# Buffer-release waits in the ScalarE loop that builds the scaled lane one-hots for the permutation matmuls

A Trainium2 kernel in raw Bass, reviewed for correctness before it was run.

## The reference

~~~python
import numpy as np
import jax
import jax.numpy as jnp
def _softmax(x, axis=-1):
    return jax.nn.softmax(x, axis=axis)
def _gelu(x):
    return jax.nn.gelu(x, approximate=True)
def _silu(x):
    return jax.nn.silu(x)
def _sigmoid(x):
    return jax.nn.sigmoid(x)
def _layernorm(x, axis=-1, eps=1e-05):
    m = jnp.mean(x, axis=axis, keepdims=True)
    v = jnp.var(x, axis=axis, keepdims=True)
    return (x - m) / jnp.sqrt(v + eps)
def _scatter_add(tgt, idx, src, axis=0):
    return tgt.at[idx].add(src)
def _segment_sum(src, seg, n):
    return jax.ops.segment_sum(src, seg, n)
kernel_name = 'mk_gnn_ffn_d1_gnn_r32_936020'
def setup_inputs(seed: int=0):
    np.random.seed(seed)
    _w = jnp.asarray
    def _rec_inputs():
        import jax
        import jax.numpy as jnp
        _gk = jax.random.key(seed)
        x = -0.0002117 + 1 * jax.random.normal(jax.random.fold_in(_gk, 1), (3125, 256), jnp.float32)
        _s = jax.random.randint(jax.random.fold_in(_gk, 2), (25000,), 0, 3125, jnp.int32)
        _d = jax.random.randint(jax.random.fold_in(_gk, 3), (25000,), 0, 3125, jnp.int32)
        _loop = jnp.arange(3125, dtype=jnp.int32)
        src = jnp.concatenate([_s, _d, _loop])
        dst = jnp.concatenate([_d, _s, _loop])
        _o = jnp.argsort(dst, stable=True)
        src = src[_o]
        dst = dst[_o]
        edge_weight = jax.random.uniform(jax.random.fold_in(_gk, 12), (53125,), jnp.float32, 0.0, 1)
        return (x, src, dst, edge_weight)
    x, src, dst, edge_weight = _rec_inputs()
    def _L0_gnn_setup():
        import jax, jax.numpy as jnp
        import numpy as np
        N_NODES = 3125
        N_EDGES = 100000
        IN_C = 256
        OUT_C = 256
        key = jax.random.key(seed)
        k1, k2, k3, k4, k5 = jax.random.split(key, 5)
        limit = float(np.sqrt(6.0 / (IN_C + OUT_C)))
        W = jax.random.uniform(k2, (IN_C, OUT_C), jnp.float32, -limit, limit)
        return {'x': jax.random.normal(k1, (N_NODES, IN_C), jnp.float32), 'W': W, 'bias': jnp.zeros((OUT_C,), jnp.float32), 'edge_row': jax.random.randint(k3, (N_EDGES,), 0, N_NODES, jnp.int32), 'edge_col': jax.random.randint(k4, (N_EDGES,), 0, N_NODES, jnp.int32), 'edge_val': jax.random.uniform(k5, (N_EDGES,), jnp.float32)}
    _L0_gnn_all = _L0_gnn_setup()
    _L0_gnn_in = {k: v for k, v in _L0_gnn_all.items() if k in ('W', 'bias')}
    del _L0_gnn_all
    def _L0_ffn_setup():
        import jax, jax.numpy as jnp
        import numpy as np
        B, N, D = (16, 128, 256)
        NUM_EXPERTS, TOP_K, HEADS = (4, 2, 4)
        N_EDGES = 32768
        LN_EPS = 1e-05
        def _layernorm(x, g, b):
            mu = x.mean(-1, keepdims=True)
            var = ((x - mu) ** 2).mean(-1, keepdims=True)
            return (x - mu) * jax.lax.rsqrt(var + LN_EPS) * g + b
        def _forward(x, edge_index, W_gat, att_src, att_dst, b_gat, ln_gamma, ln_beta, W1, b1, W2, b2):
            Bc, Nc, Dc = x.shape
            M = Bc * Nc
            x_flat = x.reshape(M, Dc)
            h = (x_flat @ W_gat).reshape(M, HEADS, NUM_EXPERTS)
            loops = jnp.arange(M, dtype=edge_index.dtype)
            src = jnp.concatenate([edge_index[0], loops])
            dst = jnp.concatenate([edge_index[1], loops])
            a_src = (h * att_src).sum(-1)
            a_dst = (h * att_dst).sum(-1)
            e = jax.nn.leaky_relu(a_src[src] + a_dst[dst], negative_slope=0.2)
            e_max = jax.ops.segment_max(e, dst, num_segments=M)
            ee = jnp.exp(e - e_max[dst])
            denom = jax.ops.segment_sum(ee, dst, num_segments=M)
            alpha = ee / (denom[dst] + 1e-16)
            msg = h[src] * alpha[:, :, None]
            agg = jax.ops.segment_sum(msg, dst, num_segments=M).reshape(M, HEADS * NUM_EXPERTS) + b_gat
            scores = _layernorm(agg, ln_gamma, ln_beta).reshape(M, HEADS, NUM_EXPERTS).mean(1)
            scores = scores.reshape(Bc, Nc, NUM_EXPERTS)
            topk_s, topk_i = jax.lax.top_k(scores, TOP_K)
            w = jax.nn.softmax(topk_s, axis=-1)
            out = jnp.zeros_like(x)
            for ei in range(NUM_EXPERTS):
                g = jnp.where(topk_i == ei, w, 0.0).sum(-1)
                hh = jax.nn.gelu(x @ W1[ei] + b1[ei], approximate=False)
                out = out + g[..., None] * (hh @ W2[ei] + b2[ei])
            return out
        key = jax.random.key(seed)
        ks = jax.random.split(key, 8)
        s = 0.05
        return {'x': jax.random.normal(ks[0], (B, N, D), jnp.float32), 'W_gat': jax.random.normal(ks[1], (D, HEADS * NUM_EXPERTS), jnp.float32) * s, 'att_src': jax.random.normal(ks[2], (HEADS, NUM_EXPERTS), jnp.float32) * s, 'att_dst': jax.random.normal(ks[3], (HEADS, NUM_EXPERTS), jnp.float32) * s, 'b_gat': jnp.zeros((HEADS * NUM_EXPERTS,), jnp.float32), 'ln_gamma': jnp.ones((HEADS * NUM_EXPERTS,), jnp.float32), 'ln_beta': jnp.zeros((HEADS * NUM_EXPERTS,), jnp.float32), 'W1': jax.random.normal(ks[4], (NUM_EXPERTS, D, 2 * D), jnp.float32) * s, 'b1': jnp.zeros((NUM_EXPERTS, 2 * D), jnp.float32), 'W2': jax.random.normal(ks[5], (NUM_EXPERTS, 2 * D, D), jnp.float32) * s, 'b2': jnp.zeros((NUM_EXPERTS, D), jnp.float32), 'edge_index': jax.random.randint(ks[6], (2, N_EDGES), 0, B * N, jnp.int32)}
    _L0_ffn_all = _L0_ffn_setup()
    _L0_ffn_in = {k: v for k, v in _L0_ffn_all.items() if k in ('W_gat', 'att_src', 'att_dst', 'b_gat', 'ln_gamma', 'ln_beta', 'W1', 'b1', 'W2', 'b2', 'edge_index')}
    del _L0_ffn_all
    return {'x': x, 'src': src, 'dst': dst, 'edge_weight': edge_weight, 'L0_gnn_W': _L0_gnn_in['W'], 'L0_gnn_bias': _L0_gnn_in['bias'], 'L0_ffn_W_gat': _L0_ffn_in['W_gat'], 'L0_ffn_att_src': _L0_ffn_in['att_src'], 'L0_ffn_att_dst': _L0_ffn_in['att_dst'], 'L0_ffn_b_gat': _L0_ffn_in['b_gat'], 'L0_ffn_ln_gamma': _L0_ffn_in['ln_gamma'], 'L0_ffn_ln_beta': _L0_ffn_in['ln_beta'], 'L0_ffn_W1': _L0_ffn_in['W1'], 'L0_ffn_b1': _L0_ffn_in['b1'], 'L0_ffn_W2': _L0_ffn_in['W2'], 'L0_ffn_b2': _L0_ffn_in['b2'], 'L0_ffn_edge_index': _L0_ffn_in['edge_index']}
def reference(x, src, dst, edge_weight, L0_gnn_W, L0_gnn_bias, L0_ffn_W_gat, L0_ffn_att_src, L0_ffn_att_dst, L0_ffn_b_gat, L0_ffn_ln_gamma, L0_ffn_ln_beta, L0_ffn_W1, L0_ffn_b1, L0_ffn_W2, L0_ffn_b2, L0_ffn_edge_index):
    import jax
    import jax.numpy as jnp
    def _L0_gnn_ref(x, W, bias, edge_row, edge_col, edge_val):
        import jax, jax.numpy as jnp
        import numpy as np
        N_NODES = 3125
        N_EDGES = 100000
        IN_C = 256
        OUT_C = 256
        h = x @ W
        msgs = h[edge_col] * edge_val[:, None]
        agg = jax.ops.segment_sum(msgs, edge_row, num_segments=N_NODES)
        return agg + bias
    def _L0_ffn_ref(x, W_gat, att_src, att_dst, b_gat, ln_gamma, ln_beta, W1, b1, W2, b2, edge_index):
        import jax, jax.numpy as jnp
        import numpy as np
        B, N, D = (16, 128, 256)
        NUM_EXPERTS, TOP_K, HEADS = (4, 2, 4)
        N_EDGES = 32768
        LN_EPS = 1e-05
        def _layernorm(x, g, b):
            mu = x.mean(-1, keepdims=True)
            var = ((x - mu) ** 2).mean(-1, keepdims=True)
            return (x - mu) * jax.lax.rsqrt(var + LN_EPS) * g + b
        def _forward(x, edge_index, W_gat, att_src, att_dst, b_gat, ln_gamma, ln_beta, W1, b1, W2, b2):
            Bc, Nc, Dc = x.shape
            M = Bc * Nc
            x_flat = x.reshape(M, Dc)
            h = (x_flat @ W_gat).reshape(M, HEADS, NUM_EXPERTS)
            loops = jnp.arange(M, dtype=edge_index.dtype)
            src = jnp.concatenate([edge_index[0], loops])
            dst = jnp.concatenate([edge_index[1], loops])
            a_src = (h * att_src).sum(-1)
            a_dst = (h * att_dst).sum(-1)
            e = jax.nn.leaky_relu(a_src[src] + a_dst[dst], negative_slope=0.2)
            e_max = jax.ops.segment_max(e, dst, num_segments=M)
            ee = jnp.exp(e - e_max[dst])
            denom = jax.ops.segment_sum(ee, dst, num_segments=M)
            alpha = ee / (denom[dst] + 1e-16)
            msg = h[src] * alpha[:, :, None]
            agg = jax.ops.segment_sum(msg, dst, num_segments=M).reshape(M, HEADS * NUM_EXPERTS) + b_gat
            scores = _layernorm(agg, ln_gamma, ln_beta).reshape(M, HEADS, NUM_EXPERTS).mean(1)
            scores = scores.reshape(Bc, Nc, NUM_EXPERTS)
            topk_s, topk_i = jax.lax.top_k(scores, TOP_K)
            w = jax.nn.softmax(topk_s, axis=-1)
            out = jnp.zeros_like(x)
            for ei in range(NUM_EXPERTS):
                g = jnp.where(topk_i == ei, w, 0.0).sum(-1)
                hh = jax.nn.gelu(x @ W1[ei] + b1[ei], approximate=False)
                out = out + g[..., None] * (hh @ W2[ei] + b2[ei])
            return out
        return _forward(x, edge_index, W_gat, att_src, att_dst, b_gat, ln_gamma, ln_beta, W1, b1, W2, b2)
    x = x + _L0_gnn_ref(_layernorm(x, axis=-1), L0_gnn_W, L0_gnn_bias, src, dst, edge_weight)
    x = x + _L0_ffn_ref(_layernorm(x, axis=-1)[None], L0_ffn_W_gat, L0_ffn_att_src, L0_ffn_att_dst, L0_ffn_b_gat, L0_ffn_ln_gamma, L0_ffn_ln_beta, L0_ffn_W1, L0_ffn_b1, L0_ffn_W2, L0_ffn_b2, L0_ffn_edge_index)[0]
    return x
_drawn_inputs = setup_inputs
def setup_inputs(seed=0):
    import zlib
    import numpy as np
    out = dict(_drawn_inputs(seed))
    spreads = {'L0_gnn_bias': (0.0, 0.1),
     'L0_ffn_b_gat': (0.0, 0.1),
     'L0_ffn_ln_gamma': (1.0, 0.2),
     'L0_ffn_ln_beta': (0.0, 0.1),
     'L0_ffn_b1': (0.0, 0.388),
     'L0_ffn_b2': (0.0, 0.294)}
    factors = {'L0_ffn_att_src': 3.552, 'L0_ffn_att_dst': 4.674}
    for name, (base, spread) in spreads.items():
        noise = np.random.default_rng([zlib.crc32(name.encode()), seed]).standard_normal(out[name].shape)
        drawn = base * np.exp(spread * noise) if base else spread * noise
        out[name] = jnp.asarray(drawn.astype(out[name].dtype))
    for name, factor in factors.items():
        out[name] = (out[name] * factor).astype(out[name].dtype)
    return out
~~~

## The kernel before

This version passed the check below.

Parts that the change does not touch are left out, as marked.

~~~python
import concourse.bass as bass
from concourse import mybir
from contextlib import ExitStack
P = 128
class Steps:
    def __init__(self, engine, sem):
        self.engine, self.sem, self.value, self.offset = engine, sem, 0, 0
    def mark(self, instruction):
        self.value += 1
        instruction.then_inc(self.sem, 1)
    def wait(self):
        self.engine.wait_ge(self.sem, self.value + self.offset)
    def done(self, instruction):
        self.mark(instruction)
        self.wait()
    def enter(self, index, per_turn):
        self.begun, self.per_turn, self.offset = self.value, per_turn, index * per_turn
    def leave(self, turns):
        assert self.value == self.begun + self.per_turn, self.value - self.begun
        self.value, self.offset = self.begun + turns * self.per_turn, 0
def gnn_moe_kernel(nc, x, src, dst, edge_weight, W, bias, W_gat, att_src, att_dst, b_gat,
                   ln_gamma, ln_beta, W1, b1, W2, b2, edge_index, out):
    F32, I32, F16, BF16 = mybir.dt.float32, mybir.dt.int32, mybir.dt.float16, mybir.dt.bfloat16
    ALU, ACT, AX = mybir.AluOpType, mybir.ActivationFunctionType, mybir.AxisListType.X
    ds = bass.ds
    N, D = x.shape
    KD = D // P
    NT = -(-N // P)
    N_LAST = N - (NT - 1) * P
    NP_ = NT * P
    E1 = src.shape[0]
    HALF = 13
    G = 2 * HALF
    NG = -(-E1 // (P * G))
    C1 = NG * G
    E1_LAST = E1 - (P - 1) * C1
    U = 8
    K1 = -(-((P * C1 + (P - 1) * NT) // P) // U) * U
    L = -(-(P * G + 2 * (P - 1) * NT) // P // 2) * 2
    EX, _, HID = W1.shape
    KH = HID // P
    HEADS = att_src.shape[0]
    CH = HEADS * EX
    ROW = CH + 2 * HEADS
# ... lines 45 to 50 left out
    CG = -(-C2T // NG)
    SUB = 4
    SUBS = U2 // SUB
    LOOPS = -(-NT // U2)
    COUNT_TURNS = 3
    RANK_0 = COUNT_TURNS
    PLACE_TURN = RANK_0 + T2
    MOVE_0 = PLACE_TURN + 1
    MARK_0 = MOVE_0 + T2
    SLOTS = 6
    C2G = -(-C2 // SLOTS) * SLOTS
    NS = CH + HEADS
# ... lines 63 to 66 left out
    LN_EPS = 1e-5
    BIG = 1e30
    MIDDLE = float(NP_ // 2)
    NO_CHUNK = 4096.0
    BLK = 512
    TB = BLK // P
    NBLK = NT // TB
    assert NT == NBLK * TB + 1 and NP_ // 2 <= 2048
    ctx = ExitStack()
    with ctx:
        def sb(name, shape, dt=F32):
            return ctx.enter_context(nc.sbuf_tensor(name, shape, dt))
        def sem(name):
            return ctx.enter_context(nc.semaphore(name))
        h_dram = nc.dram_tensor("h_rows", [NP_, D], F32, kind="Internal").ap()
        gat_dram = nc.dram_tensor("gat_rows", [NP_, ROW], F32, kind="Internal").ap()
        sums_dram = nc.dram_tensor("gat_sums", [P * C2, NS], F32, kind="Internal").ap()
        rows_dram = nc.dram_tensor("gat_key_rows", [C2T, 2, P], F16, kind="Internal").ap()
        y_dram = nc.dram_tensor("expert_rows", [NP_, EX, D], F32, kind="Internal").ap()
# ... lines 86 to 91 left out
        REGION = max(4 * K1 + 9 * C1, (4 * HEADS + 3) * C2)
# ... lines 93 to 125 left out
        TK = C2T // 3
        key_rows, _ = part(big_w, n_, [3, 2 * P], F16)
        key_rows = key_rows.rearrange("p b (v e) -> p b v e", v=2)[0:TK, :, :, :]
        VS, _ = part(big_w, 0, [C2, NS])
        h_ff, _ = part(big_h, 0, [2, KH, BLK])
        olane1, _ = part(big_h, 0, [2, HALF, P])
        GT, _ = part(big_g, 0, [C2G, ROW])
        ochunk, n_ = part(big_g, 0, [2, HALF, L])
        pay_oh, n_ = part(big_g, n_, [2, HALF, 2 * L])
        PT, _ = part(big_g, 0, [C2T + 1, NT])
# ... lines 136 to 230 left out
        bank = [ctx.enter_context(nc.psum_tensor(f"bank{i}", [P, 512], F32)) for i in range(8)]
        AGG = 4
        def agg_bank(u):
            return bank[(0, 1, 4, 5)[u % AGG]][:, 0:D]
        names = """ld_src ld_dst ld_wt ld_x ld_w ld_keys ld_ffw pads_set consts dve_step pool_step
# ... lines 236 to 241 left out
            keys_T keys_T_copied key_rows_sent olT_squares olT_ready ranked r_mm r_used
            lanes_ready lane_squares lane_hots perm_ready perm_scaled perm_used perm_mm perm_taken
            table_ready table_sent gat_free gat_idx_copied gat_idx_read
            up_mm up_free down_mm down_taken y_ready
# ... lines 246 to 248 left out
        S = {n: sem(n) for n in names}
# ... lines 250 to 307 left out
            with sp.Fori(0, NBLK) as i:
                for e in range(EX):
                    store_y(i * TB, TB, e, i * EX + (e + 1))
            for e in range(EX):
                store_y(NBLK * TB, 1, e, NBLK * EX + e + 1)
            sp.wait_ge(S["sums_ready"], 1)
            sp.dma_start(sums_dram.rearrange("(p c) s -> p (c s)", p=P), VS.rearrange("p c s -> p (c s)")).then_inc(S["sums_sent"], 16)
            for s in range(2):
                sp.wait_ge(y_stored[s], 16 * (EX // 2) * (NBLK + 1))
            sp.wait_ge(S["down_mm"], 2 * TB + EX * (NBLK * TB + 1))
            for t in range(NT):
                if t >= 3:
                    sp.wait_ge(S["y_used"], t - 2)
                sp.dma_start(y_in[:, t % 3, :, :], y_dram[t * P:(t + 1) * P, :, :]).then_inc(y_loaded[t % 3], 16)
                if t >= 3:
                    sp.wait_ge(S["out_ready"], t - 2)
                    sp.dma_start(out[(t - 3) * P:(t - 2) * P, :], xs[:, t - 3, :]).then_inc(S["out_sent"], 16)
            for t in range(NT - 3, NT):
                sp.wait_ge(S["out_ready"], t + 1)
                rows = P if t < NT - 1 else N_LAST
                sp.dma_start(out[t * P:t * P + rows, :], xs[0:rows, t, :]).then_inc(S["out_sent"], 16)
            sp.wait_ge(S["out_sent"], 16 * NT)
        @block.gpsimd
        def _(pool):
            steps = Steps(pool, S["pool_step"])
            steps.mark(pool.memset(xs[:, NT - 1, :], 0.0))
            for v in (src1, dst1, payload[:, 0, :]):
                steps.mark(pool.memset(v, 0))
            steps.wait()
            pool.nop().then_inc(S["pads_set"], 1)
            steps.mark(pool.memset(ident[:, :], 0.0))
            steps.mark(pool.memset(ones[:, :], 1.0))
            steps.mark(pool.memset(tri[:, :], 1.0))
            steps.mark(pool.memset(first_g[:, :, :], 1.0))
            steps.mark(pool.memset(zero_row[:, :], 0.0))
            steps.mark(pool.memset(eps_c[:, :], LN_EPS))
            for v, pattern, cm in ((iota16[:, :], [[1, 512]], 0), (iota_k[:, :], [[1, K1]], 0), (iota_p[:, :], [[0, 1]], 1)):
                steps.mark(pool.iota(v, pattern=pattern, base=0, channel_multiplier=cm, allow_small_or_imprecise_dtypes=True))
            steps.wait()
            steps.mark(pool.memset(first_g[:, :, 0:1], 0.0))
            steps.mark(pool.affine_select(out=ident[:, :], in_=ident[:, :], compare_op=ALU.not_equal, fill=1.0, base=0,
                                          pattern=[[-1, P]], channel_multiplier=1))
            steps.mark(pool.affine_select(out=tri[:, :], in_=tri[:, :], compare_op=ALU.is_gt, fill=0.0, base=0,
                                          pattern=[[1, P]], channel_multiplier=-1))
            steps.mark(pool.iota(key2[:, 0:NT], pattern=[[P, NT]], base=0, channel_multiplier=1))
            steps.mark(pool.iota(src2[:, 0:NT], pattern=[[P, NT]], base=0, channel_multiplier=1))
            steps.wait()
            steps.done(pool.memset(tri16[:, :], 1.0))
            steps.done(pool.affine_select(out=tri16[:, :], in_=tri16[:, :], compare_op=ALU.is_gt, fill=0.0, base=0,
                                          pattern=[[-1, P]], channel_multiplier=1))
            pool.nop().then_inc(S["consts"], 1)
            pool.wait_ge(S["ranks_done"], 1)
            pool.wait_ge(S["ld_keys"], 32)
            steps.mark(pool.memset(lo2, -1.0))
            steps.mark(pool.memset(hi2, -1.0))
            steps.mark(pool.memset(val2, 0.0))
            steps.wait()
            steps.mark(pool.tensor_copy(lo2[:, 0:C2], key2[:, :]))
            steps.mark(pool.memset(keyc2[:, :], 0.0))
            steps.mark(pool.tensor_copy(hi2[:, 0:C2], key_tile))
            steps.mark(pool.tensor_scalar(val2[:, 0:C2], src2[:, :], MIDDLE, None, ALU.subtract))
            steps.wait()
            steps.done(pool.tensor_scalar(keyc2[:, 0:C2], hi2[:, 0:C2], float(P), MIDDLE, ALU.mult, ALU.subtract))
            steps.mark(pool.tensor_tensor(keyc2[:, 0:C2], keyc2[:, 0:C2], lo2[:, 0:C2], ALU.add))
            steps.mark(pool.memset(val2[:, C2T:C2T + NT], 1.0))
            steps.wait()
            pool.nop().then_inc(S["keys_ready"], 1)
            for t in range(NT):
                steps.mark(pool.tensor_scalar(OH[:, :, t], hi2, float(t), None, ALU.is_equal))
            steps.wait()
            pool.nop().then_inc(S["tile_hots_ready"], 1)
            with pool.Fori(0, NG) as g:
                pool.wait_ge(S["hots_used"], g * 2 + 1)
                steps.enter(g, 1)
                steps.done(pool.tensor_copy(lane_now[:, :], lane1[:, ds(g * G, HALF)]))
                steps.leave(NG)
                pool.nop(nofuse=True)
                for c in range(HALF):
                    last = pool.tensor_scalar(olane1[:, 0, c, :], iota_k[:, 0:P], lane_now[:, c:c + 1], None, ALU.is_equal)
                last.then_inc(S["lane_hots_ready"], 1)
            pool.wait_ge(S["edges_ready"], 1)
            for u in range(T5):
                pool.wait_ge(h_sent[u], 16 * (NT // T5))
            def gather_turn(turn, side, slots, rows, numbers, table, free, copied, landed):
                pool.tensor_copy(idx_turn[:, side, 0:slots], numbers[:, ds(turn * slots, slots)]).then_inc(copied, 1)
                pool.wait_ge(copied, turn + 1)
                for u in range(slots):
                    pool.wait_ge(free, turn * slots + (u + 1))
                    pool.nop(nofuse=True)
                    pool.indirect_dma_start(rows[:, u, :], None, table,
                                            bass.IndirectOffsetOnAxis(ap=idx_turn[:, side, u:u + 1], axis=0)).then_inc(landed[u], 16)
            def gather_all(turns, *how):
                with pool.Fori(0, turns // 2) as i:
                    gather_turn(i * 2, 0, *how)
                    gather_turn(i * 2 + 1, 1, *how)
                for turn in range(turns // 2 * 2, turns):
                    gather_turn(turn, 0, *how)
            gather_all(K1 // U, U, msgs, idx_s, h_dram, S["slots_free"], S["idx_copied"], gathered)
            pool.wait_ge(S["slots_free"], U + K1)
            pool.wait_ge(S["perm_taken"], 1)
            pool.wait_ge(S["table_sent"], 16)
            gather_all(C2G // SLOTS, SLOTS, gat_slot, src_sorted, gat_dram, S["gat_free"], S["gat_idx_copied"], gat_in)
            pool.wait_ge(S["sums_sent"], 16)
            for t in range(NT):
                pool.indirect_dma_start(node_sums[:, t, :], None, sums_dram,
                                        bass.IndirectOffsetOnAxis(ap=endpos[:, t:t + 1], axis=0)).then_inc(sums_in, 16)
        def ln_act(act, which):
            out_rows = (lambda i, u: h_out[:, u, :]) if which == "a" else (lambda i, u: GT[:, ds(i * T5 + u, 1), 0:CH])
            def copy(i, u):
                act.wait_ge(S[f"xn_T_{which}"], T5 + i * T5 + (u + 1))
                act.wait_ge(S[f"proj_mm_{which}"], i * T5 + (u + 1))
                if which == "b":
                    act.wait_ge(S["xT_done"], i * T5 + (u + 1))
                view = bank[u][:, 0:D].rearrange("p (k n) -> p k n", k=KD)
                nc.scalar.activation(xnT[:, u, :, :], view, ACT.Copy).then_inc(S[f"xnT_copied_{which}"], 1)
            def take(i, u, first):
                act.wait_ge(S[f"proj_mm_{which}"], T5 + i * T5 + (u + 1))
                if which == "a" and not first:
                    act.wait_ge(h_sent[u], i * 16)
                width = D if which == "a" else CH
                nc.scalar.activation(out_rows(i, u), bank[5 + u % 3][:, 0:width], ACT.Copy).then_inc(S[f"proj_taken_{which}"], 1)
            def turn(i, first=False):
                for u in range(T5 + 1):
                    if u < T5:
                        copy(i, u)
                    if u:
                        take(i, u - 1, first)
            turn(0, True)
            with act.Fori(1, NT // T5) as i:
                turn(i)
        @block.scalar
        def _(act):
            act.nop().then_inc(S["xnT_copied_a"], T5)
            act.nop().then_inc(S["xnT_copied_b"], T5)
            act.nop().then_inc(S["proj_taken_a"], 2)
            act.nop().then_inc(S["proj_taken_b"], 2)
            act.nop().then_inc(S["group_copied"], 2)
            act.nop().then_inc(S["cnt_copied"], 1)
            act.nop().then_inc(S["up_free"], KH)
            act.nop().then_inc(S["down_taken"], TB)
            act.wait_ge(S["var_a"], 1)
            nc.scalar.activation(rstd[:, 1, :], rstd[:, 0, :], ACT.Sqrt).then_inc(S["std_a"], 1)
            ln_act(act, "a")
            for n in range(6):
                act.wait_ge(S["keys_T"], n + 1)
                nc.scalar.activation(key_rows[:, n // 2, n % 2, :], bank[n][0:TK, 0:P], ACT.Copy).then_inc(S["keys_T_copied"], 1)
            act.wait_ge(S["keys_ready"], 1)
            def group_leaves(g, side):
                act.wait_ge(S["hots_used"], g * 2 + 4)
                act.wait_ge(S["group_T_mm"], g + 1)
                nc.scalar.activation(group_sb[:, :, :], bank[3 + side][:, 0:2 * L].rearrange("p (v l) -> p v l", v=2),
                                     ACT.Copy).then_inc(S["group_copied"], 1)
            def counts_leave(g):
                act.wait_ge(S["cnt_mm"], g + 2)
                nc.scalar.activation(CT[:, ds(g * CG, CG), :], bank[0][:, 0:CG * NT].rearrange("p (u t) -> p u t", u=CG),
                                     ACT.Copy).then_inc(S["cnt_copied"], 1)
            def group_T_leaves(g):
                act.wait_ge(S["group_T_mm"], g + 2)
                act.wait_ge(S["moved_mm"], g + 2)
                nc.scalar.activation(group_T[:, :, :], bank[5][0:L, 0:2 * P].rearrange("p (v l) -> p v l", v=2),
                                     ACT.Copy).then_inc(S["group_T_copied"], 1)
            def squares(g, columns):
                for u in columns:
                    last = nc.scalar.activation(ol1[:, u, :], iota16[:, 0:P], ACT.Square, scale=-1.0, bias=lo2[:, ds(g * CG + u, 1)])
                last.then_inc(S["squares_ready"], 1)
            def sort_turn(g, side, first=False):
                if not first:
                    group_leaves(g - 1, 1 - side)
                    counts_leave(g - 1)
                squares(g, range(CG // 2))
                if not first:
                    group_T_leaves(g - 1)
                squares(g, range(CG // 2, CG))
                act.wait_ge(S["squares_ready"], g * 2 + 2)
                nc.scalar.activation(ol1, ol1, ACT.Relu, scale=-2.0, bias=ones[:, 0:1]).then_inc(S["ol_ready"], 1)
            sort_turn(0, 0, True)
            sort_turn(1, 1)
            with act.Fori(1, NG // 2) as i:
                for side in range(2):
                    sort_turn(i * 2 + side, side)
            group_leaves(NG - 1, 1)
            counts_leave(NG - 1)
            group_T_leaves(NG - 1)
            def row_hots(i, side, first):
                k = i * 2 + side
                act.wait_ge(rows_landed[side], i * 16 + 16)
                if not first:
                    act.wait_ge(S["r_mm"], k - 1)
                nc.scalar.activation(olT[side], rows2[:, side, :, 0, :], ACT.Square, scale=-1.0, bias=iota_p[:, 0:1]).then_inc(S["olT_squares"], 1)
                act.wait_ge(S["olT_squares"], k + 1)
                nc.scalar.activation(olT[side], olT[side], ACT.Relu, scale=-2.0, bias=ones[:, 0:1]).then_inc(S["olT_ready"], 1)
            for u in range(T5):
                act.wait_ge(h_sent[u], 16 * (NT // T5))
            for side in range(2):
                row_hots(0, side, True)
            with act.Fori(1, T2 // 2) as i:
                for side in range(2):
                    row_hots(i, side, False)
            act.wait_ge(S["lanes_ready"], 1)
            with act.Fori(0, T2 + LOOPS) as i:
                act.wait_ge(S["perm_used"], i * SUBS + SUBS)
                for u in range(U2):
                    last = nc.scalar.activation(olane2[:, u, :], iota16[:, 0:P], ACT.Square, scale=-1.0, bias=lane2[:, ds(i * U2 + u, 1)])
                last.then_inc(S["lane_squares"], 1)
                act.wait_ge(S["lane_squares"], i + 1)
                nc.scalar.activation(olane2, olane2, ACT.Relu, scale=-2.0, bias=ones[:, 0:1]).then_inc(S["lane_hots"], 1)
                act.wait_ge(S["lane_hots"], i + 1)
                for q in range(SUBS):
                    for u in range(q * SUB, (q + 1) * SUB):
                        last = nc.scalar.activation(oval2[:, u, :], olane2[:, u, :], ACT.Copy, scale=val2[:, ds(i * U2 + u, 1)])
                    last.then_inc(S["perm_scaled"], 1)
            act.wait_ge(S["var_b"], 1)
            nc.scalar.activation(rstd[:, 1, :], rstd[:, 0, :], ACT.Sqrt).then_inc(S["std_b"], 1)
            ln_act(act, "b")
            def hidden(tokens, e, up_before, down_before):
                act.wait_ge(S["down_mm"], 2 * TB + down_before)
                for j in range(KH):
                    act.wait_ge(S["up_mm"], up_before + (j + 1))
                    nc.scalar.activation(h_ff[:, e % 2, j, 0:tokens], bank[j][:, 0:tokens], ACT.Gelu,
                                         bias=b1_sb[:, e, j:j + 1]).then_inc(S["up_free"], 1)
            def rows(tiles, e, down_before, stored_before):
                if stored_before is not None:
                    act.wait_ge(y_stored[e % 2], stored_before)
                for t in range(tiles):
                    act.wait_ge(S["down_mm"], 2 * TB + down_before + (t + 1))
                    nc.scalar.activation(y_sb[:, e % 2, t, :], bank[4 + t][:, 0:D], ACT.Copy).then_inc(S["down_taken"], 1)
                act.wait_ge(S["down_taken"], TB + down_before + tiles)
                act.nop().then_inc(S["y_ready"], 1)
            def block_act(i, first):
                for e in range(EX + 1):
                    if e < EX:
                        hidden(BLK, e, (i * EX + e) * KH, (i * EX + (e - 1)) * TB)
                    if e:
                        stored = None if first and e - 1 < 2 else (i * (EX // 2) + (e - 1) // 2) * 16
                        rows(TB, e - 1, (i * EX + (e - 1)) * TB, stored)
            act.wait_ge(S["ld_w"], 16 * (8 + EX + 1))
            block_act(0, True)
            with act.Fori(1, NBLK) as i:
                block_act(i, False)
            all_before = NBLK * EX * TB
            for e in range(EX + 1):
                if e < EX:
                    hidden(P, e, (NBLK * EX + e) * KH, all_before - TB if e == 0 else all_before + e - 1)
                if e:
                    rows(1, e - 1, all_before + e - 1, (NBLK * (EX // 2) + (e - 1) // 2) * 16)
            act.wait_ge(S["exp_in"], 1)
            nc.scalar.activation(e_e[:, :, :], e_e[:, :, :], ACT.Exp).then_inc(S["exp_out"], 1)
            act.wait_ge(S["var_c"], 1)
            nc.scalar.activation(pair[:, 1, :], pair[:, 0, :], ACT.Sqrt).then_inc(S["std_c"], 1)
            act.wait_ge(S["wexp_in"], 1)
            nc.scalar.activation(gate[:, :, :], gate[:, :, :], ACT.Exp).then_inc(S["wexp_out"], 1)
        def ln_pe(pe, which):
            rhs = w_sb if which == "a" else wgat_sb
            width = D if which == "a" else CH
            def transpose(i, u):
                pe.wait_ge(S[f"xn_ready_{which}"], i * T5 + (u + 1))
                pe.wait_ge(S[f"xnT_copied_{which}"], i * T5 + (u + 1))
                for k in range(KD):
                    last = nc.tensor.transpose(bank[u][:, k * P:(k + 1) * P], xn[:, u, k * P:(k + 1) * P], ident[:, :])
                last.then_inc(S[f"xn_T_{which}"], 1)
            def project(i, u):
                pe.wait_ge(S[f"xnT_copied_{which}"], T5 + i * T5 + (u + 1))
                pe.wait_ge(S[f"proj_taken_{which}"], i * T5 + (u + 1))
                for k in range(KD):
                    last = nc.tensor.matmul(bank[5 + u % 3][:, 0:width], xnT[:, u, k, :], rhs[:, k, :],
                                            start=(k == 0), stop=(k == KD - 1))
                last.then_inc(S[f"proj_mm_{which}"], 1)
            with pe.Fori(0, NT // T5) as i:
                for u in range(T5 + 1):
                    if u < T5:
                        transpose(i, u)
                    if u:
                        project(i, u - 1)
            pe.wait_ge(S[f"proj_taken_{which}"], 2 + NT)
        @block.tensor
        def _(pe):
            pe.nop().then_inc(S["xn_T_a"], T5)
            pe.nop().then_inc(S["xn_T_b"], T5)
            pe.nop().then_inc(S["proj_mm_a"], T5)
            pe.nop().then_inc(S["proj_mm_b"], T5)
            pe.nop().then_inc(S["hots_used"], 2)
            pe.nop().then_inc(S["moved_mm"], 2)
            pe.nop().then_inc(S["group_T_mm"], 1)
            pe.nop().then_inc(S["slots_free"], U)
            pe.nop().then_inc(S["cnt_mm"], 1)
            pe.nop().then_inc(S["perm_used"], SUBS)
            pe.nop().then_inc(S["down_mm"], 2 * TB)
            pe.wait_ge(S["consts"], 1)
            pe.wait_ge(S["counts_ready"], 1)
            flat = cnt[0][:, :, :].rearrange("p b g -> p (b g)")
            nc.tensor.matmul(bank[0][:, 0:NT * NG], tri[:, :], flat, start=True, stop=True)
            nc.tensor.matmul(bank[1][:, 0:NT * NG], ones[:, :], flat, start=True, stop=True).then_inc(S["counts_mm"], 1)
            pe.wait_ge(S["ends_ready"], 1)
            nc.tensor.matmul(bank[2][0:NT, 0:1], bucket[0:1, 3, :], ones[0:1, 0:1], start=True, stop=True).then_inc(S["ends_mm"], 1)
            pe.wait_ge(S["geq_ready"], 1)
            nc.tensor.matmul(bank[3][0:1, 0:K1], ones[0:NT, 0:1], geq, start=True, stop=True).then_inc(S["geq_mm"], 1)
            pe.wait_ge(S["ld_w"], 16 * (8 + EX + 1))
            ln_pe(pe, "a")
            pe.wait_ge(S["keys_ready"], 1)
            for n in range(6):
                nc.tensor.transpose(bank[n][0:TK, 0:P], (lo2, keyc2)[n % 2][:, n // 2 * TK:(n // 2 + 1) * TK], ident[:, :]).then_inc(S["keys_T"], 1)
            for v in range(2):
                nc.tensor.matmul(bank[6 + v][:, 0:K1], zero_row[:, 0:P], zero_row[:, :], start=True, stop=False)
            pe.wait_ge(S["tile_hots_ready"], 1)
            pe.wait_ge(S["keys_T_copied"], 6)
            def sum_half(g, side, half):
                if half == 0:
                    pe.wait_ge(S["group_copied"], g + 1)
                    pe.wait_ge(S["lane_hots_ready"], g + 1)
                pe.wait_ge(S["hots_ready"], g * 2 + (half + 1))
                for c in range(HALF):
                    last = nc.tensor.matmul(bank[3 + side][:, 0:2 * L], olane1[:, half, c, :], pay_oh[:, half, c, :],
                                            start=(half == 0 and c == 0), stop=(half == 1 and c == HALF - 1))
                last.then_inc(S["hots_used"], 1)
            def transpose_group(g):
                pe.wait_ge(S["group_copied"], g + 3)
                for v in range(2):
                    last = nc.tensor.transpose(bank[5][0:L, v * P:(v + 1) * P], group_sb[:, v, :], ident[:, :])
                last.then_inc(S["group_T_mm"], 1)
            def move_group(g, side):
                pe.wait_ge(S["group_T_copied"], g + 1)
                pe.wait_ge(S["ogc_ready"], g + 1)
                for v in range(2):
                    last = nc.tensor.matmul(bank[6 + v][:, 0:K1], group_T[:, v, :], ogc[:, side, :], start=False, stop=False)
                last.then_inc(S["moved_mm"], 1)
            def sort_turn(g, side, first=False):
                sum_half(g, side, 0)
                if not first:
                    transpose_group(g - 1)
                sum_half(g, side, 1)
                if not first:
                    move_group(g - 1, 1 - side)
                pe.wait_ge(S["ol_ready"], g + 1)
                pe.wait_ge(S["cnt_copied"], g + 1)
                for u in range(CG):
                    last = nc.tensor.matmul(bank[0][:, u * NT:(u + 1) * NT], ol1[:, u, :],
                                            OH[:, ds(g * CG + u, 1), :].rearrange("p a t -> p (a t)"), start=True, stop=True)
                last.then_inc(S["cnt_mm"], 1)
            sort_turn(0, 0, True)
            sort_turn(1, 1)
            with pe.Fori(1, NG // 2) as i:
                for side in range(2):
                    sort_turn(i * 2 + side, side)
            transpose_group(NG - 1)
            move_group(NG - 1, 1)
            for v in range(2):
                last = nc.tensor.matmul(bank[6 + v][:, 0:K1], zero_row[:, 0:P], zero_row[:, :], start=False, stop=True)
            last.then_inc(S["moved_all"], 1)
            def sum_chunk(turn, u):
                pe.wait_ge(S["onehot_ready"], turn * U + (u + 1))
                pe.wait_ge(S["agg_free"], turn * U + (u + 1))
                pe.wait_ge(gathered[u], turn * 16 + 16)
                nc.tensor.matmul(agg_bank(u), S1[:, u, :], msgs[:, u, :], start=True, stop=True).then_inc(S["slots_free"], 1)
            def move(k, q, into):
                pe.wait_ge(S["perm_scaled"], k * SUBS + (q + 1))
                pe.wait_ge(S["perm_ready"], k * SUBS + (q + 1))
                for u in range(q * SUB, (q + 1) * SUB):
                    last = nc.tensor.matmul(into[:, 0:C2], oval2[:, u, :], ocol[:, u, :], start=False, stop=False)
                last.then_inc(S["perm_used"], 1)
            pe.wait_ge(S["cnt_copied"], NG + 1)
            for u in range(U):
                sum_chunk(0, u)
            pe.wait_ge(S["tot2_ready"], 1)
            nc.tensor.matmul(bank[2][:, 0:NT], tri[:, :], bucket[:, 0, :], start=True, stop=True)
            nc.tensor.matmul(bank[3][:, 0:NT], ones[:, :], bucket[:, 0, :], start=True, stop=True).then_inc(S["base2_mm"], 1)
            with pe.Fori(1, COUNT_TURNS) as i:
                for u in range(U):
                    sum_chunk(i, u)
            pe.wait_ge(S["places_ready"], 1)
            def rank_turn(i, side):
                k = i * 2 + side
                for u in range(U):
                    sum_chunk(k + RANK_0, u)
                    if u == 0:
                        pe.wait_ge(S["olT_ready"], k + 1)
                        pe.wait_ge(S["r_used"], k + 1)
                        for c in range(U2):
                            last = nc.tensor.matmul(bank[6 + side][:, c * NT:(c + 1) * NT], olT[side][:, c, :],
                                                    PT[:, ds(k * U2 + c, 1), :].rearrange("p a t -> p (a t)"), start=True, stop=True)
                        last.then_inc(S["r_mm"], 1)
            with pe.Fori(0, T2 // 2) as i:
                for side in range(2):
                    rank_turn(i, side)
            for b in range(2):
                nc.tensor.matmul(bank[2 + b][:, 0:C2], zero_row[:, 0:P], zero_row[:, 0:C2], start=True, stop=False)
            for u in range(U):
                sum_chunk(PLACE_TURN, u)
            def move_turn(k, into):
                for u in range(U):
                    sum_chunk(k + MOVE_0, u)
                    if u in (3, 5, 7):
                        move(k, (u - 3) // 2, into)
            with pe.Fori(0, T2) as i:
                move_turn(i, bank[2])
            with pe.Fori(T2, T2 + LOOPS) as i:
                move_turn(i, bank[3])
            for b in range(2):
                last = nc.tensor.matmul(bank[2 + b][:, 0:C2], zero_row[:, 0:P], zero_row[:, 0:C2], start=False, stop=True)
            last.then_inc(S["perm_mm"], 1)
            pe.wait_ge(S["agg_free"], K1 + AGG)
            pe.wait_ge(S["perm_taken"], 1)
            ln_pe(pe, "b")
            def up(tokens, e, off, up_before):
                for j in range(KH):
                    pe.wait_ge(S["up_free"], up_before + (j + 1))
                    for k in range(KD):
                        last = nc.tensor.matmul(bank[j][:, 0:tokens], W1_sb[:, k, e, j * P:(j + 1) * P],
                                                xT[:, k, ds(off, tokens)], start=(k == 0), stop=(k == KD - 1))
                    last.then_inc(S["up_mm"], 1)
# ... lines 717 to 753 left out
        def _(dve):
            steps = Steps(dve, S["dve_step"])
            V = nc.vector
# ... lines 757 to 1019 left out
            def move_hots(k, q):
                dve.wait_ge(S["perm_used"], k * SUBS + (q + 1))
                for u in range(q * SUB, (q + 1) * SUB):
                    last = V.tensor_scalar(ocol[:, u, :], iota16[:, 0:C2], col2[:, ds(k * U2 + u, 1)], None, ALU.is_equal)
# ... lines 1024 to 1180 left out
_NAMES = ["x", "src", "dst", "edge_weight", "L0_gnn_W", "L0_gnn_bias", "L0_ffn_W_gat", "L0_ffn_att_src", "L0_ffn_att_dst",
          "L0_ffn_b_gat", "L0_ffn_ln_gamma", "L0_ffn_ln_beta", "L0_ffn_W1", "L0_ffn_b1", "L0_ffn_W2", "L0_ffn_b2",
          "L0_ffn_edge_index"]
def kernel(**inputs):
# ... lines 1185 to 1190 left out
    for name in _NAMES:
        a = _np.ascontiguousarray(inputs[name])
        arrays[f"in_{name}"] = a
        args.append(nc.dram_tensor(f"in_{name}", a.shape, _mybir.dt.from_np(a.dtype), kind="ExternalInput").ap())
    shape = inputs["x"].shape
    args.append(nc.dram_tensor("out_rows", shape, _mybir.dt.float32, kind="ExternalOutput").ap())
# ... lines 1197 to 1199 left out
~~~

## The change

The ScalarE loop builds lane one-hots in `olane2`, scales them by `val2` into `oval2`, and hands `oval2` to TensorE in sub-batches. Until now each trip began only after TensorE had finished every permutation matmul of the previous trip. The change lets the Square and Relu passes of the next trip run while those matmuls are still going. ScalarE now holds back only the copy into each sub-batch of `oval2`, until TensorE has released that sub-batch.

~~~diff
--- before.py
+++ after.py
@@ -504,16 +504,16 @@
                 for side in range(2):
                     row_hots(i, side, False)
             act.wait_ge(S["lanes_ready"], 1)
             with act.Fori(0, T2 + LOOPS) as i:
-                act.wait_ge(S["perm_used"], i * SUBS + SUBS)
                 for u in range(U2):
                     last = nc.scalar.activation(olane2[:, u, :], iota16[:, 0:P], ACT.Square, scale=-1.0, bias=lane2[:, ds(i * U2 + u, 1)])
                 last.then_inc(S["lane_squares"], 1)
                 act.wait_ge(S["lane_squares"], i + 1)
                 nc.scalar.activation(olane2, olane2, ACT.Relu, scale=-2.0, bias=ones[:, 0:1]).then_inc(S["lane_hots"], 1)
                 act.wait_ge(S["lane_hots"], i + 1)
                 for q in range(SUBS):
+                    act.wait_ge(S["perm_used"], i * SUBS + (q + 1))
                     for u in range(q * SUB, (q + 1) * SUB):
                         last = nc.scalar.activation(oval2[:, u, :], olane2[:, u, :], ACT.Copy, scale=val2[:, ds(i * U2 + u, 1)])
                     last.then_inc(S["perm_scaled"], 1)
             act.wait_ge(S["var_b"], 1)
~~~

## The check

The check is the build for the chip, then a run in the instruction-level simulator with its race detector on. The run must end, and the outputs must be finite and agree with the reference within bounds. The ways it can end:

A. it passes
B. a data race: two accesses to the same memory (SBUF, PSUM or DRAM) that nothing orders, a PSUM bank conflict among them
C. a semaphore race: a wait that different increments can meet, or an increment or clear that is not ordered with a wait and can change what the wait sees
D. deadlock or hang: instructions wait on each other for ever, whether the build finds the cycle, the simulator stops, or the run times out
E. NaN or inf turns up in an output or on the way
F. wrong values: finite, but they differ from the reference by more than the check allows
G. a read of memory that was never written or still holds another tile's data, or an access out of bounds
H. the build refuses the kernel: no space, an operand or instruction that the hardware rules do not allow, or a check of the builder such as low-precision accumulation
I. the chip stops the program with an error

## The review, before the run

**Sizes.** TensorE calls `move` at `u in (3, 5, 7)` with `(u - 3) // 2`, so there are three sub-batches. That gives SUBS = 3, SUB = 4 and U2 = 12. NT is 25, so LOOPS is 3.

**`oval2`, ScalarE writes against TensorE reads.** This is the buffer the wait must protect.
- TensorE preloads `perm_used` with SUBS = 3, and each `move(k, q)` adds one.
- When `move(i-1, q)` completes, the count is 3 + 3(i-1) + q + 1 = 3i + q + 1.
- The new wait is `act.wait_ge(S["perm_used"], i * SUBS + (q + 1))`, which is exactly that number.
- For i = 1, q = 0 the wait is 4, met by `move(0, 0)`. For i = 0 the waits are 1, 2 and 3, all met by the preload, as the old wait of 3 was.
- The last trip, i = T2+2, asks for at most 3(T2+3). TensorE reaches that after trip T2+1.
- DVE already uses the same formula in `move_hots` for `ocol`, the other operand of these matmuls.

**`oval2`, ScalarE to TensorE.** `perm_scaled` still rises three times per trip, on the last copy of each sub-batch. `move` still waits for `k * SUBS + (q + 1)`. Safe.

**`olane2`, write-after-write and read-after-write.**
- Its accesses in the shown code are all on ScalarE: the Squares, the in-place Relu and the Copies. TensorE reads `oval2` and `ocol`, never `olane2`.
- Relu waits on `lane_squares` at i + 1, and the copies wait on `lane_hots` at i + 1.
- The next trip's Squares overwrite what Relu wrote, and ScalarE has already waited for that Relu.

**`olane2`, write-after-read.** This place deserves the least trust.
- The Copies of trip i-1 read `olane2`; the Squares of trip i write it.
- Previously the full `perm_used` wait closed this through TensorE, since a finished `move` implies finished copies.
- Now no semaphore shows that the copies of trip i-1 completed. The last copies wait only for moves of trip i-2. Only ScalarE's program order remains.
- The Trainium skill's PSUM page describes a strict FIFO queue for ScalarE and VectorE. The same-engine hazard that the VectorE page reports is a later read seeing stale data after an unfinished write.
- Here the order is reversed. The read of an earlier instruction precedes the write of a later one in an in-order pipeline.
- The distance is also large: from the Copy of slot u in trip i-1 to the Square of the same slot lie eleven other ScalarE instructions.
- The detector could still demand a completion wait for this order. The visible code has no other uncovered write-after-read on ScalarE to prove it does not.

**Semaphore race.** `perm_used` is raised only by TensorE, by the preload and then in program order. `lane_squares`, `lane_hots` and `perm_scaled` keep one producer and unchanged counts. Safe.

**Deadlock.** ScalarE (i, q) needs `move(i-1, q)`. That move needs `perm_scaled` from trip i-1, already issued, and `perm_ready` from DVE, whose `perm_used` wait also points one trip back. There is no cycle, and no wait is later than before.

**Entry and exit of the loop.** At trip 0 the old wait never blocked, so whatever earlier buffers share space with `olane2` or `oval2` is no less protected. After the loop, the next ScalarE wait is `var_b`, untouched. The storage declarations are not shown; `olane2` and `oval2` are taken as disjoint.

**Inputs.** `lane2` is final after `lanes_ready`, and `val2` and `ones` were set earlier. Running the Squares earlier reads nothing newer than trip 0 already required.

**Build rules.** A register-valued wait ahead of an activation with a `ds(...)` scalar existed before (`lane_hots` ahead of the Copy). Back-to-back waits exist in `group_T_leaves`.

**Numerics.** The operations, operands and accumulation order are the same.

A 0.63, B 0.29, C 0.01, D 0.02, E 0.01, F 0.02, G 0.01, H 0.01, I 0.00

Forecast: A

## The result

The version failed with a data race.

~~~text
RaceCondition: Single-core race (core 0)
WRITE(big_t) without proper synchronization with prior op READ(big_t) which is Activation instruction #471, but this WRITE is only synchronized with Activation instructions through #470.
Prior Instruction I-1507 : ACT Activation out=[dt.float16@big_t_set+4908:[[12800, 128], [1, 128]]] in=[dt.float16@big_t_set+3372:[[12800, 128], [1, 128]], 0, dt.float32@region_set:R[Activation_tmp_1505][[5504, 128], [1, 1]], 0] func=ActivationFunctionType.Copy 
Current Instruction I-1413 : ACT Activation out=[dt.float16@big_t_set+3372:[[12800, 128], [1, 128]]] in=[dt.float16@iota16_set:[[512, 128], [1, 128]], dt.float32@region_set:R[Activation_tmp_1411][[5504, 128], [1, 1]], -1, 0] func=ActivationFunctionType.Square 
~~~

## The repair

A later version passed the same check. Against the failing version:

~~~diff
--- before.py
+++ after.py
@@ -437,18 +437,19 @@
                 turn(i)
         @block.scalar
         def _(act):
             act.nop().then_inc(S["xnT_copied_a"], T5)
             act.nop().then_inc(S["xnT_copied_b"], T5)
             act.nop().then_inc(S["proj_taken_a"], 2)
             act.nop().then_inc(S["proj_taken_b"], 2)
             act.nop().then_inc(S["group_copied"], 2)
             act.nop().then_inc(S["cnt_copied"], 1)
+            act.nop().then_inc(S["perm_scaled"], 1)
             act.nop().then_inc(S["up_free"], KH)
             act.nop().then_inc(S["down_taken"], TB)
             act.wait_ge(S["var_a"], 1)
             nc.scalar.activation(rstd[:, 1, :], rstd[:, 0, :], ACT.Sqrt).then_inc(S["std_a"], 1)
             ln_act(act, "a")
             for n in range(6):
                 act.wait_ge(S["keys_T"], n + 1)
                 nc.scalar.activation(key_rows[:, n // 2, n % 2, :], bank[n][0:TK, 0:P], ACT.Copy).then_inc(S["keys_T_copied"], 1)
             act.wait_ge(S["keys_ready"], 1)
@@ -499,18 +500,19 @@
             for u in range(T5):
                 act.wait_ge(h_sent[u], 16 * (NT // T5))
             for side in range(2):
                 row_hots(0, side, True)
             with act.Fori(1, T2 // 2) as i:
                 for side in range(2):
                     row_hots(i, side, False)
             act.wait_ge(S["lanes_ready"], 1)
             with act.Fori(0, T2 + LOOPS) as i:
+                act.wait_ge(S["perm_scaled"], i * SUBS + 1)
                 for u in range(U2):
                     last = nc.scalar.activation(olane2[:, u, :], iota16[:, 0:P], ACT.Square, scale=-1.0, bias=lane2[:, ds(i * U2 + u, 1)])
                 last.then_inc(S["lane_squares"], 1)
                 act.wait_ge(S["lane_squares"], i + 1)
                 nc.scalar.activation(olane2, olane2, ACT.Relu, scale=-2.0, bias=ones[:, 0:1]).then_inc(S["lane_hots"], 1)
                 act.wait_ge(S["lane_hots"], i + 1)
                 for q in range(SUBS):
                     act.wait_ge(S["perm_used"], i * SUBS + (q + 1))
                     for u in range(q * SUB, (q + 1) * SUB):
@@ -653,19 +655,19 @@
             for v in range(2):
                 last = nc.tensor.matmul(bank[6 + v][:, 0:K1], zero_row[:, 0:P], zero_row[:, :], start=False, stop=True)
             last.then_inc(S["moved_all"], 1)
             def sum_chunk(turn, u):
                 pe.wait_ge(S["onehot_ready"], turn * U + (u + 1))
                 pe.wait_ge(S["agg_free"], turn * U + (u + 1))
                 pe.wait_ge(gathered[u], turn * 16 + 16)
                 nc.tensor.matmul(agg_bank(u), S1[:, u, :], msgs[:, u, :], start=True, stop=True).then_inc(S["slots_free"], 1)
             def move(k, q, into):
-                pe.wait_ge(S["perm_scaled"], k * SUBS + (q + 1))
+                pe.wait_ge(S["perm_scaled"], k * SUBS + (q + 2))
                 pe.wait_ge(S["perm_ready"], k * SUBS + (q + 1))
                 for u in range(q * SUB, (q + 1) * SUB):
                     last = nc.tensor.matmul(into[:, 0:C2], oval2[:, u, :], ocol[:, u, :], start=False, stop=False)
                 last.then_inc(S["perm_used"], 1)
             pe.wait_ge(S["cnt_copied"], NG + 1)
             for u in range(U):
                 sum_chunk(0, u)
             pe.wait_ge(S["tot2_ready"], 1)
             nc.tensor.matmul(bank[2][:, 0:NT], tri[:, :], bucket[:, 0, :], start=True, stop=True)
~~~

## Which parts matter

Each of these was run through the same check:

- only the part of the repair at lines 446 to 446 (from `act.nop().then_inc(S["up_free"], KH)`) of the failing version: failed with a data race, as before
- only the part of the repair at lines 508 to 508 (from `for u in range(U2):`) of the failing version: deadlocked ("DeadlockException: Deadlock detected! / simulate(): machine quiescent with 5 timeline(s) still parked — deadlock: /   core 0 I-177: parked on SemWait { wait: SyncWait { sync_type: semaphore, id: 172, ant_name: Some("perm_taken"), wait_mode: sem_ge_imm, wait_value: Some(1), wait_reg: None }, receive_overhead_ns: 0 }")
- only the part of the repair at lines 662 to 662 (from `pe.wait_ge(S["perm_scaled"], k * SUBS + (q + 1))`) of the failing version: failed with a data race, as before
- the repair without its part at lines 446 to 446 (from `act.nop().then_inc(S["up_free"], KH)`) of the failing version: deadlocked ("DeadlockException: Deadlock detected! / simulate(): machine quiescent with 5 timeline(s) still parked — deadlock: /   core 0 I-177: parked on SemWait { wait: SyncWait { sync_type: semaphore, id: 172, ant_name: Some("perm_taken"), wait_mode: sem_ge_imm, wait_value: Some(1), wait_reg: None }, receive_overhead_ns: 0 }")
- the repair without its part at lines 508 to 508 (from `for u in range(U2):`) of the failing version: failed with a data race, as before
- the repair without its part at lines 662 to 662 (from `pe.wait_ge(S["perm_scaled"], k * SUBS + (q + 1))`) of the failing version: failed with a data race, as before

## Why

**The fault.** The change deleted `act.wait_ge(S["perm_used"], i * SUBS + SUBS)` from the top of the trip. That wait protected `oval2`. It also ordered two ScalarE accesses to `olane2`: the Copies of trip i-1 read it, and the Squares of trip i overwrite it.

The old chain went through TensorE. `perm_used` at 3i+3 means `move(i-1, 2)` finished. That move had waited for `perm_scaled` at 3i, which the last Copy of trip i-1 raises. So every Copy of trip i-1 was known to be complete before the first Square of trip i.

The new waits, `act.wait_ge(S["perm_used"], i * SUBS + (q + 1))`, stand after the Squares. They are right for `oval2` and come too late for `olane2`.

**The message.**
- Input and output of the Copy are 4908 - 3372 = 1536 = 12 × 128 elements apart. That fits U2 = 12, with `oval2` lying directly after `olane2`.
- The Square writes offset 3372, the slot the Copy reads.
- Count ScalarE's activations before the loop. There is 1 Sqrt, 50 copies in `ln_act`, and 6 for `key_rows`.
- The 16 sort turns give 16 × 19 + 48 = 352, and `row_hots` gives 24 × 2 = 48. The total is 457. This takes NG = 16, CG = 18 and T2 = 24; the lines that set CG and T2 are partly left out, but the sum fits.
- Trip 0's Squares are then #458 to #469, its Relu is #470, and its Copy of slot 0 is #471.

So the message reads plainly. When the Square of slot 0 in trip 1 issues, ScalarE's last knowledge of itself is `act.wait_ge(S["lane_hots"], i + 1)`, which covers the Relu, #470. Trip 0's `perm_used` waits for 1, 2 and 3 were met by the preload and say nothing about Copies. Nothing covers #471.

**The repair.** The line that orders the pair is `act.wait_ge(S["perm_scaled"], i * SUBS + 1)` at the top of the trip. With the preload of 1, that value is reached when all three sub-batches of trip i-1 are copied. ScalarE now waits for its own Copies and not for TensorE's matmuls, so the intended overlap stays. It is a real ordering, not a way to quiet the checker.

The other two lines keep the counts right:
- `act.nop().then_inc(S["perm_scaled"], 1)` lets trip 0 through. Without it, ScalarE waits at the top of trip 0 for an increment that only a later Copy of the same trip makes. Both runs with the wait but no preload deadlocked. The `perm_taken` waiter in the printed message is downstream of this stall.
- `pe.wait_ge(S["perm_scaled"], k * SUBS + (q + 2))` makes up for the preload. Without it, by count, `move(0, 0)` would have its `perm_scaled` wait met before any Copy ran and could read `oval2` too early. That run failed with a data race, but its message is not printed, so the pair is an inference.

The preload alone, the shifted TensorE wait alone, and those two together all failed with a data race: none of them puts a wait before the Squares.

A shorter form would be `act.wait_ge(S["perm_scaled"], i * SUBS)` with no preload and the old TensorE wait. Not run; nothing shown says whether the build takes a wait for 0 at trip 0.

## On a chip

Probably only the checker objects. The Trainium skill's "ScalarE: Activation LUTs" says back-to-back ACTIVATEs overlap by about 93 ns, and eleven other activations lie between the Copy of a slot and the Square that overwrites it, each longer than that by the same page's formula. That is an inference: no run on a chip is shown, and no page states that this write-after-read is safe without a wait.

## The review in hindsight

The review found the exact pair and the reason: "Now no semaphore shows that the copies of trip i-1 completed." It also noted that the deleted wait had closed the pair through TensorE. It still forecast A and left B at 0.29.

"Only ScalarE's program order remains" was right. The step that went wrong is the weight then given to arguments about a strict FIFO and eleven instructions of distance. Those bear on harm on a chip. The check's race detector is a separate question, and the review, though it allowed that the detector could demand a wait, judged it likelier that program order would satisfy it.

The code pointed the other way. Within the same loop ScalarE waits for its own Squares through `lane_squares` and for its own Relu through `lane_hots`, so program order was not trusted there, though those waits cover reads after writes.

GpSimd's `lane_now` is a closer parallel. One trip's `tensor_scalar` reads it and the next trip's `tensor_copy` overwrites it, on one engine. `pool.wait_ge(S["hots_used"], g * 2 + 1)` covers that, through TensorE's wait on `lane_hots_ready`: the same shape of chain that the change cut.

The review remarked that no other uncovered write-after-read was visible on ScalarE, and took this as leaving the matter open. In a kernel that had passed the detector, it was some evidence that such pairs have to be covered, though parts of the code are left out.

The counts for `perm_used` and `oval2` were right.

## What to carry to other kernels

When a wait is moved or narrowed, list every buffer it ordered, including those that only the waiting engine touches. A wait on a consumer can also be the only proof that the engine's own earlier reads are complete. In hand-synchronised code under this race detector, program order on one engine did not cover a read followed by an overwrite one trip later; a wait on the last reader's semaphore did. When a semaphore gains a preload, shift every other wait on it by the same amount: here the preload without the shift raced, and the new wait without the preload deadlocked.
